# A change to a kernel

A Trainium2 kernel in Tile. Each change is traced through the code before it is run; then its result is given, and at the end why.

## The inputs

From the reference program:

~~~python
kernel_name = 'mk_gnn_resnorm_d4_gnn_r32_0a8a3d'
~~~

The reference program's inputs, by name, type and shape:

~~~text
x: float32 [3125, 256]
src: int32 [50000]
dst: int32 [50000]
edge_attr_10: float32 [50000, 10]
edge_attr_4: float32 [50000, 4]
L0_gnn_w_in: float32 [256, 256]
L0_gnn_b_in: float32 [256]
L0_gnn_ln1_g: float32 [2, 256]
L0_gnn_ln1_b: float32 [2, 256]
L0_gnn_ln2_g: float32 [2, 256]
L0_gnn_ln2_b: float32 [2, 256]
L0_gnn_wq: float32 [2, 256, 256]
L0_gnn_bq: float32 [2, 256]
L0_gnn_wk: float32 [2, 256, 256]
L0_gnn_bk: float32 [2, 256]
L0_gnn_wv: float32 [2, 256, 256]
L0_gnn_bv: float32 [2, 256]
L0_gnn_wo: float32 [2, 256, 256]
L0_gnn_bo: float32 [2, 256]
L0_gnn_w1: float32 [2, 256, 1024]
L0_gnn_b1: float32 [2, 1024]
L0_gnn_w2: float32 [2, 1024, 256]
L0_gnn_b2: float32 [2, 256]
L1_gnn_W: float32 [256, 64]
L1_gnn_Wl: float32 [4, 64]
L1_gnn_Wr: float32 [4, 64]
L1_gnn_b: float32 [64]
L2_gnn_W1: float32 [256, 256]
L2_gnn_b1: float32 [256]
L2_gnn_W2: float32 [256, 256]
L2_gnn_b2: float32 [256]
L2_gnn_a: float32 [1]
L3_gnn_w_00_0: float32 [64, 64]
L3_gnn_w_11_0: float32 [64, 64]
L3_gnn_w_01_1: float32 [64, 64]
L3_gnn_w_10_1: float32 [64, 64]
L3_gnn_fc_w1: float32 [10, 64]
L3_gnn_fc_w2: float32 [64, 1]
~~~

## The kernel

This version passes the check below. Parts that the changes do not touch are left out, as marked.

~~~python
import math
from contextlib import ExitStack
import concourse.bass as bass
import concourse.tile as tile
from concourse import mybir
from concourse.masks import make_identity
F32 = mybir.dt.float32
I32 = mybir.dt.int32
I16 = mybir.dt.int16
BF16 = mybir.dt.bfloat16
AF = mybir.ActivationFunctionType
ALU = mybir.AluOpType
AX = mybir.AxisListType
PSUM = bass.MemoryType.PSUM
DRAM = bass.MemoryType.DRAM
P = 128
D = 256
N = 3125
NN = 25
NP = NN * P
E = 50000
NT = 391
EP = NT * P
G = 5
NC = 16
TC = 25
CE = TC * P
H = 8
DH = D // H
FF = 1024
LAYERS = 2
H1, D1 = 4, 64
# ... lines 33 to 37 left out
NHI, NLO = NP // 64, 64
# ... lines 39 to 41 left out
CAP = S * P
SL = 8
W = 40
ER = 408
EL = ER * P
# ... lines 47 to 54 left out
RS = 1280
# ... lines 56 to 62 left out
class General:
    def __init__(self, ctx, tc, a, shared):
# ... lines 65 to 67 left out
        self.dram = ctx.enter_context(tc.tile_pool(name="dram", bufs=1, space=DRAM))
# ... lines 69 to 137 left out
    def sort(self, key_i, key_f, row_pool, tag):
# ... lines 139 to 141 left out
        with tc.tile_pool(name="so1", bufs=1) as cp:
# ... lines 143 to 148 left out
            ones = cp.tile([NHI, NLO], F32, name="ones")
# ... lines 150 to 189 left out
            before = cp.tile([P, NT], F32, name="before")
# ... lines 191 to 244 left out
    def order(self, table, width, span, tag):
        nc, k = self.nc, self.keep
        o = Order()
        o.rows = k.tile([P, NT, width], F32, name="rows_" + tag)
# ... lines 249 to 301 left out
    def edge_sums(self, o, table, width, load, mult, extra=None):
        nc, tc = self.nc, self.tc
        to = table[:EP, :].rearrange("(p j) f -> p j f", p=P)
        with tc.tile_pool(name="es", bufs=2) as sp, \
                tc.tile_pool(name="esk", bufs=2, space=PSUM) as pk, \
                tc.tile_pool(name="eso", bufs=3, space=PSUM) as po:
            for j0, n in GROUPS:
# ... lines 309 to 318 left out
                for i in range(n):
                    acc = po.tile([P, 512], F32, name="acc")
# ... lines 321 to 333 left out
    def node_sums(self, o, table, last, t, out, width, sbuf, psum):
# ... lines 335 to 339 left out
        acc = psum.tile([P, width], F32, name="carry")
# ... lines 341 to 344 left out
    def chunk_keys(self, o):
        nc, tc = self.nc, self.tc
        rows = self.dram.tile([NC * TC, P], F32, name="key_rows")
# ... lines 348 to 437 left out
    def qkv(self, l, h, s_self):
# ... lines 439 to 442 left out
        with tc.tile_pool(name="qkv1", bufs=1) as cp, tc.tile_pool(name="qkv", bufs=2) as sp, \
# ... lines 444 to 457 left out
            for t in range(NN):
# ... lines 459 to 476 left out
                scores = nc.vector.tensor_reduce(s_self[:, t, :], qk.rearrange("p (h d) -> p h d", d=DH),
                                                 AX.X, ALU.add)
        return (q_tab, k_tab, v_tab), scores
    def attention_block(self, l, h, s_self, tables, o, key_rows):
        nc, tc, a = self.nc, self.tc, self.a
        q_tab, k_tab, v_tab = tables
        scale = 1.0 / math.sqrt(DH)
        W = D + H
        sums = self.sums_table(f"att{l}", W + H, (W, -BIG))
        with ExitStack() as at:
            ep = at.enter_context(tc.tile_pool(name="att2", bufs=1))
# ... lines 488 to 528 left out
        with ExitStack() as at:
# ... lines 530 to 541 left out
            with tc.tile_pool(name="agg1", bufs=1) as gp, tc.tile_pool(name="agg", bufs=2) as sp, \
# ... lines 543 to 556 left out
                rz = gp.tile([P, NN, H], F32, name="rz")
# ... lines 558 to 622 left out
    def layer0(self, h, s_self, tables, o):
        nc, tc = self.nc, self.tc
        key_rows = self.chunk_keys(o)
        for l in range(LAYERS):
            if l:
                tables, _ = self.qkv(l, h, s_self)
# ... lines 629 to 642 left out
    def layer1(self, o):
        nc, tc, a = self.nc, self.tc, self.a
        W = D + H1
# ... lines 646 to 691 left out
        with tc.tile_pool(name="l1n1", bufs=1) as cp, tc.tile_pool(name="l1n", bufs=2) as sp, \
# ... lines 693 to 697 left out
            bf = b.rearrange("p h d -> p (h d)")
            mv = cp.tile([P, NN, 2], F32, name="mv_x")
            for t in range(NN):
                res = sp.tile([P, W], F32, name="res1")
                self.node_sums(o, sums, last, t, res, W, sp, pp)
                rz = sp.tile([P, H1], F32, name="rz1")
                nc.vector.tensor_scalar(rz, res[:, D:], 1e-12, None, op0=ALU.max)
                nc.vector.reciprocal(rz, rz)
                y = sp.tile([P, D], F32, name="y1")
# ... lines 707 to 710 left out
                neg = sp.tile([P, D], F32, name="neg")
# ... lines 712 to 732 left out
    def prelu(self, out, y, slope, sp):
        nc = self.nc
        neg = sp.tile([P, D], F32, name="neg2")
        nc.vector.tensor_scalar(neg, y, 0.0, slope, op0=ALU.min, op1=ALU.mult)
        nc.vector.scalar_tensor_tensor(out, y, 0.0, neg, op0=ALU.max, op1=ALU.add)
    def layer2(self, by_src, by_dst):
        nc, tc, a = self.nc, self.tc, self.a
        with tc.tile_pool(name="l2", bufs=1) as lp:
# ... lines 741 to 848 left out
    def run(self, out):
# ... lines 850 to 852 left out
        with tc.tile_pool(name="h", bufs=1) as hp:
            h = hp.tile([P, NN, D], F32, name="h")
            s_self = hp.tile([P, NN, H], F32, name="s_self")
            with tc.tile_pool(name="ed", bufs=1) as ep:
# ... lines 857 to 874 left out
                tables, scores = self.qkv(0, h, s_self)
# ... lines 876 to 898 left out
class Sorted(General):
# ... lines 900 to 946 left out
        for n, rows, dt in (("d", self.dst_rows, I16), ("s", self.src_rows, I32)):
# ... lines 948 to 952 left out
    def counts(self, k, cp, sp, raw):
# ... lines 954 to 965 left out
        nc.vector.scalar_tensor_tensor(code, d, float(NP), src, op0=ALU.mult, op1=ALU.add)
        more = cp.tile([P, NT], BF16, name="more")
        seen = cp.tile([P, NT], BF16, name="seen")
# ... lines 969 to 984 left out
        nc.vector.tensor_scalar(away, seen, 0.0, None, op0=ALU.is_gt)
        pad = cp.tile([P, NT], F32, name="pad")
        nc.vector.tensor_scalar(pad, d, float(NP), None, op0=ALU.is_ge)
        nc.vector.tensor_max(away, away, pad)
        behind = cp.tile([P, NT], F32, name="behind")
        nc.gpsimd.iota(behind, pattern=[[1, NT]], base=NP * NP, channel_multiplier=NT,
                       allow_small_or_imprecise_dtypes=True)
# ... lines 992 to 995 left out
    def clear(self, z, c):
        rows = self.mat[:NP * NP, :].rearrange("(p c) o -> p (c o)", p=P)
# ... lines 998 to 1000 left out
    def zeros(self):
        z = self.keep.tile([P, ZB], BF16, name="zmat")
        self.nc.vector.memset(z, 0.0)
        self.mat = self.dram.tile([NP * NP + EP, 1], BF16, name="mat")
        return z
    def fill(self, put, j, behind=None):
# ... lines 1007 to 1039 left out
    def load_qkv(self, l, cp):
# ... lines 1041 to 1055 left out
        def fold(pp):
            rows = cp.tile([P, D // P, P], F32, name="ln_rows")
# ... lines 1058 to 1067 left out
    def layernorm(self, sp, out, src, gain=None, bias=None):
        nc = self.nc
        mv = sp.tile([P, 2], F32, name="mv")
        self.stats(sp, src, mv)
        r = sp.tile([P, 1], F32, name="rstd")
        nc.scalar.activation(r, mv[:, 1:2], AF.Sqrt, bias=self.eps)
        nc.vector.reciprocal(r, r)
        nc.vector.tensor_scalar(out, src, mv[:, 0:1], r, op0=ALU.subtract, op1=ALU.mult)
        if gain is not None:
            nc.vector.tensor_mul(out, out, gain)
            nc.vector.tensor_add(out, out, bias)
# ... lines 1079 to 1087 left out
        nc.scalar.activation(out, src, AF.Identity, scale=r, bias=m)
# ... lines 1089 to 1115 left out
    def project_all(self, w, xs, wi, b, z, sp, ip, pp, mp, beside):
# ... lines 1117 to 1136 left out
        self.qkv_rows(w, NN - 1, last, sp, pp, mp)
        for t in range(NN - LATE, NN):
            self.edges_of(t)
    def scales(self, sp, mv, n):
        nc = self.nc
        r = sp.tile([P, GP], F32, name="rstd")
        nc.scalar.activation(r[:, :n], mv[:, :n, 1], AF.Sqrt, bias=self.eps)
        yield
        nc.vector.reciprocal(r[:, :n], r[:, :n])
# ... lines 1146 to 1148 left out
    def feed(self, hs, tiles, w, nxt, sp, hp, tp, mp):
        nc, n = self.nc, len(tiles)
        K = range(D // P)
        def turned(out, src):
            t = tp.tile([P, D // P, P], F32, name="xt_p")
            for k in K:
                nc.tensor.transpose(t[:, k, :], src[:, k * P:(k + 1) * P], self.ident)
            nc.scalar.copy(out, t)
# ... lines 1157 to 1159 left out
        r, m = yield from self.scales(sp, mv, n)
        xn = hp.tile([P, GP, D], F32, name="xn3")
        for i in range(n):
            nc.scalar.activation(xn[:, i, :], hs[:, i, :], AF.Identity, scale=r[:, i:i + 1], bias=m[:, i:i + 1])
        yield
        xt = hp.tile([P, D // P, GP, P], F32, name="xt2")
        for i in range(n):
            turned(xt[:, :, i, :], xn[:, i, :])
            yield
        hid = hp.tile([P, FF // P, GP * P], F32, name="hid")
        for f in range(FF // P):
            y_p = mp.tile([P, 2 * D], F32, name="mm")
# ... lines 1172 to 1174 left out
            nc.scalar.activation(hid[:, f, :n * P], y_p[:, :n * P], AF.Gelu, bias=w.b1[:, f:f + 1])
            yield
# ... lines 1177 to 1181 left out
        for i, u in enumerate(tiles):
            h = hs[:, i, :]
            nc.vector.tensor_add(h, h, w.b2)
            y_p = mp.tile([P, 2 * D], F32, name="mm")
            for f in range(FF // P):
                nc.tensor.matmul(y_p[:, :D], hid[:, f, i * P:(i + 1) * P], w.w2[:, f, :],
                                 start=(f == 0), stop=(f == FF // P - 1))
                if f == FF // P // 2 - 1:
                    yield
# ... lines 1191 to 1196 left out
            yield
        r, m = yield from self.scales(sp, mv, n)
        xn = hp.tile([P, GP, D], F32, name="xn3")
        for i, u in enumerate(tiles):
            nc.scalar.activation(xn[:, i, :], hs[:, i, :], AF.Identity, scale=r[:, i:i + 1], bias=m[:, i:i + 1])
            if nxt is None:
                nc.sync.dma_start(self.h[u * P:(u + 1) * P, :], xn[:, i, :])
        yield
        if nxt is None:
            l1 = self.l1
            for i, u in enumerate(tiles):
                xt = sp.tile([P, D // P, P], F32, name="xt")
                turned(xt, xn[:, i, :])
                yield
                y_p = mp.tile([P, 2 * D], F32, name="mm")
                for k in K:
                    nc.tensor.matmul(y_p[:, :D1 + 2 * H1], xt[:, k, :], l1.w[:, k, :], start=(k == 0), stop=(k == 1))
                yt_p = mp.tile([P, 2 * D], F32, name="mm")
# ... lines 1215 to 1219 left out
                nc.scalar.copy(yt, yt_p[:D1, :P])
                nc.sync.dma_start(l1.yt[:, u * P:(u + 1) * P], yt)
                yield
            return
        for i, u in enumerate(tiles):
            xt = sp.tile([P, D // P, P], F32, name="xt")
            turned(xt, xn[:, i, :])
            yield
            y = hp.tile([P, 3 * D], F32, name="qkv")
            for c0, c in ((0, 2 * D), (2 * D, D)):
                y_p = mp.tile([P, 2 * D], F32, name="mm")
# ... lines 1231 to 1233 left out
                if c0 == 0:
                    q = hp.tile([P, 3, D], BF16, name="q3")
                    nc.scalar.copy(q[:, 0, :], y[:, :D])
                yield
# ... lines 1238 to 1240 left out
            nc.scalar.copy(q[:, 1, :], rest)
# ... lines 1242 to 1246 left out
            yield
    def attend(self, l, qw):
        tc, a, plain = self.tc, self.a, self.nc
        nc = self.nc = InOrder(tc)
        scale = 1.0 / math.sqrt(DH)
        L, KV = D + H, 2 * D + H
        with ExitStack() as at:
            pool = lambda n, b, **k: at.enter_context(tc.tile_pool(name=n, bufs=b, **k))
            kp, op, ep, sp, hp = pool("kv", 7), pool("ohp", 3), pool("oht", 2), pool("sm", 2), pool("hidp", 1)
            qp, ap = pool("qe", 2, space=PSUM), pool("acc", 2, space=PSUM)
            ep2, tp = pool("te", 1, space=PSUM), pool("tp", 1, space=PSUM)
            mp = pool("mm", 2, space=PSUM)
            work, tiles, group, behind_all = [], {}, [], [None]
            def pump(n):
                while work and n:
                    try:
                        next(work[0])
                        n -= 1
                    except StopIteration:
                        work.pop(0)
            def fetch(t, i):
                if t < NN and i < len(self.parts_of(t)):
                    s0, n = self.parts_of(t)[i]
                    kv = kp.tile([P, PARTS[0][1], KV], F32, name="kv")
                    for s in range(n):
                        last = self.gather(kv[:, s, :2 * D], qw.kv, self.src[:, t, s0 + s:s0 + s + 1])
                    tiles[t].kv.append(kv)
                    behind_all[0] = last
                    return last
            def start(t):
# ... lines 1277 to 1282 left out
                s.keys = ep.tile([P, CAP], I16, name="keys", bufs=1)
# ... lines 1284 to 1288 left out
            def members(t):
# ... lines 1290 to 1292 left out
                s.oht = ep.tile([P, CAP], BF16, name="oht")[:, :s.n * P]
# ... lines 1294 to 1297 left out
            def scores(t):
                s = tiles[t]
                s.sc = sp.tile([P, S, H], F32, name="sc")[:, :s.n]
                for i, (h0, hn) in enumerate(self.parts_of(t)):
                    kv = s.kv[i]
                    for s0 in range(0, hn, 2):
                        n = min(2, hn - s0)
                        qe = qp.tile([P, 2, D], F32, name="qe")
                        for u in range(n):
                            for k in range(3):
                                nc.tensor.matmul(qe[:, u, :], s.slots[:, h0 + s0 + u, :], s.q[:, k, :],
                                                 start=(k == 0), stop=(k == 2))
                        nc.vector.tensor_mul(kv[:, s0:s0 + n, :D], kv[:, s0:s0 + n, :D], qe[:, :n, :])
                    nc.vector.tensor_reduce(s.sc[:, h0:h0 + hn, :],
                                            kv[:, :hn, :D].rearrange("p s (h d) -> p s h d", d=DH),
                                            AX.X, ALU.add)
                    if l == 0 and i == 0:
                        before = ep2.tile([P, S, 3 * H], F32, name="te")
                        nc.tensor.matmul(before[:, 0, :1], self.lower, self.deg[:, t:t + 1], start=True, stop=True)
                    if l == 0 and i == 1:
                        nc.vector.tensor_copy(self.row[:, t:t + 1], before[:, 0, :1])
                    pump(1)
                edges = self.scores[t % 2]
                nc.sync.dma_start(edges[:s.n * P, :].rearrange("(p s) h -> p s h", s=s.n), s.sc)
                behind = fetch(t + 1, 0) or behind_all[0]
                for c in range(FILLED[l] + t * FILL[l], FILLED[l] + (t + 1) * FILL[l]):
                    self.fill(self.put0[:, c:c + 1], c, behind)
                s.mine = sp.tile([P, W, H], F32, name="mine")
                behind_all[0] = nc.gpsimd.indirect_dma_start(
                    out=s.mine.rearrange("p w h -> p (w h)"), out_offset=None, in_=edges,
                    in_offset=bass.IndirectOffsetOnAxis(ap=self.row[:, t:t + 1], axis=0))
                s.vt = sp.tile([P, D], F32, name="vt")
                nc.sync.dma_start(s.vt, qw.kv[t * P:(t + 1) * P, D:])
            def maxima(t):
# ... lines 1332 to 1335 left out
                nc.vector.tensor_add(s.mine, s.mine, pen[:, :, None].to_broadcast([P, W, H]))
# ... lines 1337 to 1351 left out
                nc.scalar.activation(s.cs, s.cs, AF.Exp, scale=scale)
            def weights(t):
# ... lines 1354 to 1358 left out
                for i, (h0, hn) in enumerate(self.parts_of(t)):
                    nc.scalar.activation(s.kv[i][:, :hn, 2 * D:], s.sc[:, h0:h0 + hn, :], AF.Exp, scale=scale)
                for i, (h0, hn) in enumerate(self.parts_of(t)):
                    oh = op.tile([P, PARTS[0][1], P], F32, name="oh")
                    nc.vector.tensor_tensor(oh[:, :hn], self.iota[:, None, :].to_broadcast([P, hn, P]),
                                            self.key[:, t, h0:h0 + hn, None].to_broadcast([P, hn, P]),
                                            op=ALU.is_equal)
                    s.oh.append(oh)
            def values(t, i):
# ... lines 1368 to 1370 left out
                h0, hn = self.parts_of(t)[i]
                kv = s.kv[i]
                if i == 0:
                    s.acc = ap.tile([P, L], F32, name="acc")
                v = kv[:, :hn, D:2 * D].rearrange("p s (h d) -> p s h d", d=DH)
                nc.vector.tensor_mul(v, v, kv[:, :hn, 2 * D:, None].to_broadcast([P, hn, H, DH]))
                for u in range(hn):
                    nc.tensor.matmul(s.acc, s.oh[i][:, u, :], kv[:, u, D:], start=(h0 + u == 0), stop=(h0 + u == s.n - 1))
                fetch(t + 2, i + 1) if i + 1 < len(PARTS) else None
            def normal(t):
                s = tiles[t]
                rz = sp.tile([P, H], F32, name="rz")
                nc.vector.tensor_add(rz, s.cs, s.acc[:, D:])
                nc.vector.reciprocal(rz, rz)
                has = sp.tile([P, 1], F32, name="has")
                nc.vector.tensor_scalar(has, self.deg[:, t:t + 1], 0.0, None, op0=ALU.is_gt)
                nc.vector.tensor_scalar(rz, rz, has, None, op0=ALU.mult)
                head = [P, H, DH]
                vh = s.vt.rearrange("p (h d) -> p h d", d=DH)
                nc.vector.tensor_add(s.vt, s.vt, s.acc[:, :D])
                nc.vector.tensor_mul(vh, vh, rz[:, :, None].to_broadcast(head))
            def project(t):
                s = tiles[t]
                y_p = mp.tile([P, 2 * D], F32, name="mm")
# ... lines 1395 to 1397 left out
            def put(t, y_p):
                s = tiles.pop(t)
                nc.vector.tensor_add(s.h, s.h, w.bo)
                nc.vector.tensor_add(s.h, s.h, y_p[:, :D])
                group.append(t)
                if len(group) == GP or t >= NN - 3:
                    work.append(self.feed(s.hs[:, t % GP + 1 - len(group):], list(group), w, nxt, sp, hp, tp, mp))
                    if t < NN - 2:
                        work.extend(self.radial(sp, mp) for _ in range(2 if t < GP else 1))
# ... lines 1407 to 1415 left out
            for t in range(NN + 2):
# ... lines 1417 to 1424 left out
                if t < NN:
                    scores(t)
                    if t == 0:
                        fetch(1, 1)
                        fetch(1, 2)
                        w.fold(mp)
                    if t == 1:
                        nxt.fold(mp) if nxt else self.l1.fold(mp, tp)
                if 0 <= p < NN:
                    maxima(p)
                if 0 <= pp < NN:
# ... lines 1436 to 1440 left out
                    for k in range(D // P):
                        nc.tensor.transpose(t_p[:, k, :], s.vt[:, k * P:(k + 1) * P], self.ident)
                    nc.scalar.copy(s.at, t_p)
# ... lines 1444 to 1455 left out
                if 0 <= p < NN:
                    s = tiles[p]
                    vh = s.vt.rearrange("p (h d) -> p h d", d=DH)
                    nc.vector.tensor_mul(vh, vh, s.cs[:, :, None].to_broadcast([P, H, DH]))
# ... lines 1460 to 1463 left out
    def load_l1(self):
# ... lines 1465 to 1472 left out
        def fold(mp, tp):
            t = tp.tile([P, D // P, P], F32, name="xt_p")
            for k in range(D // P):
                nc.tensor.transpose(t[:D1, k, :], l1.w[:, k, :D1], self.ident)
            wt = wp.tile([D1, D // P, P], F32, name="l1_wt")
            nc.vector.tensor_copy(wt, t[:D1])
            p = mp.tile([P, 2 * D], F32, name="mm")
# ... lines 1480 to 1483 left out
    def layer0(self, qw):
        nc = self.nc
        self.scores = []
        z = self.wp.tile([P, H], F32, name="zs")
        nc.vector.memset(z, 0.0)
        for i in range(2):
            t = self.dram.tile([CAP + P, H], F32, name=f"scores{i}")
            nc.sync.dma_start(t[CAP:, :], z)
            self.scores.append(t)
# ... lines 1493 to 1495 left out
    def split(self, sp, parts, src, name="rest"):
        nc = self.nc
        nc.scalar.copy(parts[:, 0, :], src)
        r = sp.tile([P, parts.shape[-1]], F32, name=name)
        nc.vector.tensor_sub(r, src, parts[:, 0, :])
        nc.scalar.copy(parts[:, 1, :], r)
        nc.vector.tensor_sub(parts[:, 2, :], r, parts[:, 1, :])
    def layer1(self, parts):
        nc, tc, a = self.nc, self.tc, self.a
        A1 = D1 + 1
        mat = self.mat[:NP * NP, :].rearrange("(d s) o -> d (s o)", s=NP)
        with ExitStack() as at:
            pool = lambda n, b, **k: at.enter_context(tc.tile_pool(name=n, bufs=b, **k))
            cp = pool("l1c", 1)
            xe = cp.tile([P, NN, H1, A1], F32, name="xe")
            fe = cp.tile([P, NN, 2 * H1], F32, name="fe")
            b = cp.tile([P, H1, D1], F32, name="l1_b")
            vec = a["L1_gnn_b"]
            nc.sync.dma_start(b, bass.AP(tensor=vec.tensor, offset=vec.offset, ap=[[0, P], [0, H1], [1, D1]]))
            bf = b.rearrange("p h d -> p (h d)")
            l1 = self.l1
            er, xa = l1.er, l1.xa
            yt = cp.tile([D1, NP], F32, name="yt_s")
            for c in range(0, NP, 5 * P):
                nc.sync.dma_start(yt[:, c:c + 5 * P], l1.yt[:, c:c + 5 * P])
            wlb = cp.tile([D1, H1, P], F32, name="l1_wlb")
            nc.vector.tensor_copy(wlb, l1.wr[:, H1:, None].to_broadcast([D1, H1, P]))
            ones = cp.tile([P, 1], F32, name="l1_one")
            nc.vector.memset(ones, -1.0)
            top = cp.tile([P, 2 * H1], F32, name="l1_top")
            nc.vector.tensor_reduce(top, er.rearrange("p t h -> p h t"), AX.X, ALU.max)
            half = cp.tile([2 * H1, H1], F32, name="l1_half")
            nc.vector.tensor_sub(half, self.ident[:2 * H1, H1:2 * H1], self.ident[:2 * H1, :H1])
            nc.vector.tensor_scalar(half, half, 0.4, None, op0=ALU.mult)
            fr, mid = cp.tile([P, NN, H1], F32, name="fr"), cp.tile([P, H1], F32, name="l1_mid")
            with tc.tile_pool(name="l1f", bufs=1, space=PSUM) as fp:
                top_p = fp.tile([2 * H1, P], F32, name="top_p")
                nc.tensor.transpose(top_p, top, self.ident)
                most = cp.tile([2 * H1, 1], F32, name="l1_most")
                nc.vector.tensor_reduce(most, top_p, AX.X, ALU.max)
                rows = cp.tile([2 * H1, P], F32, name="l1_rows")
                nc.vector.tensor_copy(rows, most.to_broadcast([2 * H1, P]))
                mid_p = fp.tile([P, H1], F32, name="mid_p")
                nc.tensor.matmul(mid_p, rows, half, start=True, stop=True)
                nc.vector.tensor_copy(mid, mid_p)
            low = cp.tile([P, H1], F32, name="l1_low")
            nc.vector.tensor_scalar(low, mid, -1.0, None, op0=ALU.mult)
            for h in range(H1):
                nc.scalar.activation(fr[:, :, h], er[:, :, h], AF.Exp, scale=0.8, bias=mid[:, h:h + 1])
            nc.scalar.activation(fe, er, AF.Exp, scale=0.2)
            for h in range(H1):
                nc.vector.tensor_mul(xe[:, :, h, :], xa, fe[:, :, h:h + 1].to_broadcast([P, NN, A1]))
            lp, ep, mp, op, sp = pool("l1l", 2), pool("l1e", 4), pool("l1m", 4), pool("l1o", 1), pool("l1n", 2)
            ap, pp = pool("l1a", 1, space=PSUM), pool("l1t", 2, space=PSUM)
            def scores(s0, h0):
                el = lp.tile([P, 2, RS], F32, name="el")
                for h in range(2):
                    for c in range(s0, min(s0 + RS, NP), 512):
                        n = min(512, s0 + RS - c, NP - c)
                        e_p = pp.tile([P, 512], F32, name="r_p")
                        nc.tensor.matmul(e_p[:, :n], wlb[:, h0 + h, :], yt[:, c:c + n], start=True, stop=True)
# ... lines 1557 to 1569 stand in the diff
                        for c in range(0, R, 512):
                            acc = ap.tile([A1, 512], F32, name=f"acc{h - h0}_{c}")
                            accs[h, c] = acc
                    el = els.pop()
                    beside = self.edge_weights(sp, pp) if (s0, h0) == blocks[1] else iter(())
                    for t in range(NN):
                        if t == NN // 2 and (s0, h0) != blocks[-1]:
# ... lines 1577 to 1582 stand in the diff
                        nc.sync.dma_start(m[:, :R], mat[t * P:(t + 1) * P, s0:s0 + R])
                        for h in (h0, h0 + 1):
                            e = ep.tile([P, RS], F32, name="e")
                            nc.scalar.activation(e[:, :R], el[:, h - h0, :R], AF.Relu, scale=fr[:, t, h:h + 1],
                                                 bias=ones)
                            nc.vector.scalar_tensor_tensor(e[:, :R], e[:, :R], 1.0, m[:, :R],
                                                           op0=ALU.add, op1=ALU.mult)
                            for c in range(0, R, 512):
# ... lines 1591 to 1623 stand in the diff
        mat = self.mat[:NP * NP, :].rearrange("(d s) o -> d (s o)", s=NP)
        n = CT * P
        chunks = [(c * CT, CT) for c in range(NN // CT)]
        if last:
            alone = mp.tile([P, CT, n], BF16, name="m2t", bufs=3).rearrange("p c (x o) -> p (c x) o", o=P)
            nc.sync.dma_start(alone, mat[:, NP - P:].rearrange("(b p) o -> p b o", p=P))
            chunks[-1:] = [(NN - CT, CT - 1), (NN - 1, 1)]
# ... lines 1631 to 1656 stand in the diff
        nc, tc, a = self.nc, self.tc, self.a
        with ExitStack() as at:
            pool = lambda n, b, **k: at.enter_context(tc.tile_pool(name=n, bufs=b, **k))
            cp, mp, sp = pool("l2c", 1), pool("l2m", 8), pool("l2s", 2)
            ap, pp = pool("l2a", 1, space=PSUM), pool("l2p", 1, space=PSUM)
            slope = self.bcast(cp, a["L2_gnn_a"], 1, "slope")
            ws = [self.weight(cp, a[f"L2_gnn_W{n}"], f"l2_W{n}") for n in (1, 2)]
            bs = [self.bcast(cp, a[f"L2_gnn_b{n}"], D, f"l2_b{n}") for n in (1, 2)]
            mids = cp.tile([P, NN, 3, D], BF16, name="mids")
            num = cp.tile([P, NN, 5], F32, name="num2")
            out_inv = cp.tile([P, NN], F32, name="out_inv")
            def summed(acc, scale):
                y = sp.tile([P, D], F32, name="y2")
                nc.scalar.activation(y, acc[:, :D], AF.Copy, scale=scale)
                nc.vector.scalar_tensor_tensor(y, acc[:, D:], scale, y, op0=ALU.mult, op1=ALU.add)
                return y
            def tally(m, b, c):
                junk = sp.tile([P, 5 * P], BF16, name="junk2")
                nc.scalar.activation(junk, m, AF.Copy, accum_out=num[:, b, c:c + 1])
            for n in (0, 1):
                def to_dst(t, acc):
                    y = summed(acc, self.inv[:, t:t + 1])
                    yt = self.transposed(pp, sp, y, "yt2")
                    w_p = pp.tile([P, D], F32, name="w_p")
                    for k in range(D // P):
                        nc.tensor.matmul(w_p, yt[:, k, :], ws[n][:, k, :], start=(k == 0), stop=(k == 1))
                    self.split(sp, mids[:, t], w_p)
                def to_src(t, acc):
                    y = summed(acc, out_inv[:, t:t + 1])
                    nc.vector.tensor_add(y, y, bs[n])
                    if n == 0:
                        self.prelu(y, y, slope, sp)
                        self.split(sp, parts[:, t], y)
                        return
                    x = self.x[:, t, :]
                    nc.vector.tensor_add(y, y, x)
                    self.prelu(y, y, slope, sp)
                    nc.vector.tensor_add(y, y, x)
                    self.layernorm(sp, x, y)
                    self.l3_row(tab, t, sp)
                self.conv(True, parts, mp, ap, None if n else tally, to_dst)
                if n == 0:
# ... lines 1699 to 1702 left out
                    nc.vector.reciprocal(out_inv, out_inv)
                    nc.vector.tensor_mul(out_inv, out_inv, has)
                self.conv(False, mids, mp, ap, None, to_src, last=(n == 1))
    def load_edge_weights(self, cp):
# ... lines 1707 to 1715 left out
        ew.next = 0
        self.rows = self.dram.tile([EL, 4], F32, name="e_w4")
        self.ew = ew
    def radial(self, sp, mp):
        nc, a, ew, F = self.nc, self.a, self.ew, 64
        b0 = ew.next
        ew.next = b1 = min(b0 + RB, EB)
        if b0 == b1:
# ... lines 1724 to 1727 left out
        for u in range(RU):
            n = min(b1 - b0, NT - u * EB - b0)
            if n > 0:
                nc.sync.dma_start(emb[10 * u:10 * (u + 1), :n, :].rearrange("k b e -> k (b e)"),
                                  a["edge_attr_10"][:, (u * EB + b0) * P:(u * EB + b0 + n) * P])
        yield
        for b in range(b0, b1):
            p = mp.tile([P, 2 * D], F32, name="mm")
            nc.tensor.matmul(p[:, :RU * F], emb[:, b - b0, :], ew.w1.rearrange("k u f -> k (u f)"),
                             start=True, stop=True)
            hs = sp.tile([P, RU, F], F32, name="rad_h")
            nc.scalar.activation(hs.rearrange("p u f -> p (u f)"), p[:, :RU * F], AF.Silu,
                                 scale=1.0 / math.sqrt(10.0))
            nc.vector.tensor_mul(hs, hs, ew.w2[:, None, :].to_broadcast([P, RU, F]))
            nc.vector.tensor_reduce(ew.rad[:, :, b], hs, AX.X, ALU.add)
        yield
    def edge_weights(self, cp, pp):
        nc, a, rows = self.nc, self.a, self.rows
        assert self.ew.next == EB
        z = cp.tile([P, P, 4], F32, name="w4", bufs=1)
        nc.vector.memset(z[:ER - NT], 0.0)
        nc.sync.dma_start(rows[EP:, :].rearrange("(r p) i -> r p i", p=P), z[:ER - NT])
        rad = self.ew.rad.rearrange("p u b -> p (u b)")
        for c in range(LCH):
            n = min(P, NT - c * P)
            attr = cp.tile([P, P, 4], F32, name="attr")
            nc.sync.dma_start(attr[:, :n], a["edge_attr_4"][:, c * P:c * P + n, :])
            nc.vector.tensor_mul(attr[:, :n], attr[:, :n], rad[:, c * P:c * P + n, None].to_broadcast([P, n, 4]))
            tp = pp.tile([P, 2 * D], F32, name="r_p")
            tp = tp.rearrange("p (i e) -> p i e", i=4)
            for i in range(4):
                nc.tensor.transpose(tp[:n, i, :], attr[:, :n, i], self.ident)
            o = cp.tile([P, P, 4], F32, name="w4", bufs=1)
            nc.scalar.copy(o[:n].rearrange("r p i -> r i p"), tp[:n])
            nc.sync.dma_start(rows[c * P * P:(c * P + n) * P, :].rearrange("(r p) i -> r p i", p=P), o[:n])
            yield
    def l3_row(self, tab, t, sp):
# ... lines 1765 to 1767 left out
        nc.scalar.copy(y[:, M:].rearrange("p (m o) -> p o m", m=3),
                       self.x[:, t, M:].rearrange("p (o m) -> p o m", m=3))
        nc.sync.dma_start(tab[t * P:(t + 1) * P, :], y)
    def layer3(self, tab, out):
# ... lines 1772 to 1774 left out
        with ExitStack() as at:
# ... lines 1776 to 1779 left out
            for t in range(NN):
                n = self.wide(t)
                nc.sync.dma_start(w4[:, t, :n],
                                  self.rows[bass.ds(self.at[t], n * P), :].rearrange("(p s) k -> p s k", s=n))
# ... lines 1784 to 1796 left out
            for t in range(NN):
# ... lines 1798 to 1803 left out
                for s in range(last + 1):
                    ws = sp.tile([P, 4, P], F32, name="ws")
                    nc.vector.tensor_tensor(ws, oh[:, s, None, :].to_broadcast([P, 4, P]),
                                            w4[:, t, s, :, None].to_broadcast([P, 4, P]), op=ALU.mult)
# ... lines 1808 to 1813 left out
                nc.scalar.copy(sums[:, :2, :].rearrange("p a b -> p (a b)"), acc0)
                nc.scalar.copy(sums[:, 2:, :], acc1.rearrange("p m b c -> p m (b c)"))
                tp = pp.tile([P, 5, P], F32, name="tp3")
                for i in range(5):
                    nc.tensor.transpose(tp[:, i, :], sums[:, i, :], self.ident)
                st = sp.tile([P, 5, P], F32, name="st3")
                nc.scalar.copy(st, tp)
# ... lines 1821 to 1829 left out
                self.layernorm(sp, y, x)
                n = min(P, N - t * P)
                nc.sync.dma_start(out[t * P:t * P + n, :], y[:n, :])
    def prepare(self, rows, test):
        nc, tc = self.nc, self.tc
        self.h = self.dram.tile([NP, D], F32, name="h")
        with ExitStack() as at:
# ... lines 1837 to 1841 left out
            rows()
            for n in ("src_rows", "dst_rows", "e_src", "e_dst"):
                setattr(self, n, getattr(self.sh, n))
            ip, pp, mp = pool("ina", 1, space=PSUM), pool("inp", 2, space=PSUM), pool("inm", 2, space=PSUM)
            self.qw = self.load_qkv(0, cp)
            self.qw.fold(mp)
# ... lines 1848 to 1852 left out
            beside = self.counts(cp, pool("cn", 1), pool("cn2", 2), raw)
            self.project_all(self.qw, *pw, self.z, sp, ip, pp, mp, beside)
            for _ in beside:
                pass
# ... lines 1857 to 1860 left out
    def run(self, ctx, out):
# ... lines 1862 to 1874 left out
        self.l1.yt = self.dram.tile([D1, NP], F32, name="yt_d")
# ... lines 1876 to 1880 left out
        nc.vector.reciprocal(self.inv, self.inv)
        nc.vector.tensor_mul(self.inv, self.inv, has)
        tab = self.dram.tile([NP, D], F32, name="l3_tab")
        with tc.tile_pool(name="xp", bufs=1) as xp:
            self.x = xp.tile([P, NN, D], F32, name="x")
            with tc.tile_pool(name="parts", bufs=1) as pp:
                parts = pp.tile([P, NN, 3, D], BF16, name="parts")
                self.layer1(parts)
                self.layer2(parts, tab)
# ... lines 1890 to 1893 left out
    def tile(self, shape, dtype, name):
        return (self.mm if name == "mm" else self.small).tile(shape, dtype, name=name)
class Gnn:
    def __init__(self, ctx, tc, a):
# ... lines 1898 to 1901 left out
        self.dram = ctx.enter_context(tc.tile_pool(name="edram", bufs=1, space=DRAM))
        self.k = k
        sh.ident = k.tile([P, P], F32, name="ident")
        make_identity(nc, sh.ident)
# ... lines 1906 to 1913 left out
    def edge_rows(self):
# ... lines 1915 to 1918 left out
        with tc.tile_pool(name="er", bufs=1) as cp, tc.tile_pool(name="erp", bufs=1, space=PSUM) as pp:
            for n, rows, to, dt, fill in (("src", sh.src_rows, sh.e_src, I32, 0),
# ... lines 1921 to 1928 left out
                for c in range(LCH):
                    m = min(P, NT - c * P)
                    nc.tensor.transpose(tp[:m, c, :], kf[:, c * P:c * P + m], sh.ident)
# ... lines 1932 to 1944 left out
                nc.sync.dma_start(rows[:FRONT].rearrange("(r e) -> r e", r=1), front)
    def test(self, pp):
# ... lines 1947 to 1949 left out
        with tc.tile_pool(name="te", bufs=1) as cp:
# ... lines 1951 to 1957 left out
            _, nxt = shifted(1)
            _, far = shifted(W)
            ci, _ = shifted(CAP)
# ... lines 1961 to 1968 left out
            nc.vector.tensor_scalar(real, d, float(NP), None, op0=ALU.is_lt)
# ... lines 1970 to 1973 left out
            for n, v in (("td", di), ("tc", ci)):
# ... lines 1975 to 1977 left out
                tiles.append(i)
# ... lines 1979 to 1981 left out
            ones = cp.tile([P, 1], F32, name="ones1")
            nc.vector.memset(ones, 1.0)
            tot = pp.tile([P, 4, P], F32, name="rad_p")[:1, 0, :NN + 3]
            nc.tensor.matmul(tot, ones, num, start=True, stop=True)
# ... lines 1986 to 2006 left out
def _laid_out(inputs):
    import numpy as np
    arrays = {}
    for name, v in inputs.items():
        v = np.asarray(v)
        if name in ("src", "dst"):
            v = np.concatenate([v, np.full(EP - E, NP - 1, v.dtype)]).reshape(NT, P).T
        elif name == "edge_attr_4":
            v = np.concatenate([v, np.zeros((EP - E, 4), v.dtype)]).reshape(NT, P, 4).transpose(1, 0, 2)
        elif name == "edge_attr_10":
            v = np.concatenate([v, np.zeros((EP - E, 10), v.dtype)]).T
        elif name == "x":
            v = np.concatenate([v, np.zeros((NP - N, D), v.dtype)])
        elif name in ("L1_gnn_Wl", "L1_gnn_Wr"):
# ... lines 2021 to 2023 left out
def kernel(**inputs):
# ... lines 2025 to 2031 left out
    out = nc.dram_tensor("out", (N, D), F32, kind="ExternalOutput").ap()
# ... lines 2033 to 2035 left out
~~~

## The check

Each version is built for the chip and then run in the instruction-level simulator with its race detector on. The run must end, and the outputs must be finite and agree with the reference within bounds. A version can fail by a data race, a semaphore race, a deadlock, NaN or inf, wrong values, a read of memory that it has not written, or a refusal by the build. The simulator fills memory that was never written with NaN and refuses most reads of bytes that still belong to an earlier tile. Tile gives a tile its slot at its first write; tiles of one tag take their slots in the order in which the code first writes them, while other ready work may be reordered; a deadlock over slots is found when the kernel is built. The race detector takes semaphore waits and drains, with what follows from them, as order. Queue order serves between TensorE's matmuls and transposes, except in the row-tile case below; on another engine it does not order a compute instruction's write after an earlier compute instruction's read, whatever the distance. It also counts as data races, when nothing orders them, two engines on one PSUM bank and 32-partition quadrant, reads included; two matmuls from different row tiles of one tiling mode into one bank and quadrant; and two Pool instructions in which different Q7 cores both read or both write the same 16 partitions, the cores being counted from each operand's start partition. A wait on an engine's compute instruction covers its earlier compute instructions. Most reads of SBUF or PSUM bytes last written under another tensor's name are refused, padding included.

## Change 1, to the kernel above

~~~diff
--- before.py
+++ after.py
@@ -1557,13 +1557,37 @@
                         nc.scalar.activation(el[:, h, c - s0:c - s0 + n], e_p[:, :n], AF.Exp, scale=0.8,
                                              bias=low[:, h0 + h:h0 + h + 1])
                 return el
+            def finished(s0, ot):
+                pass
+            for u in range(s0 // P, min(s0 + RS, NP) // P):
+                r_p = pp.tile([P, 512], F32, name="r_p")[:, :H1 * A1].rearrange("p (h d) -> p h d", h=H1)
+                for h in range(H1):
+                    nc.tensor.transpose(r_p[:, h, :], ot[:, h, u * P - s0:(u + 1) * P - s0],
+                                        self.ident[:A1, :A1])
+                rz = sp.tile([P, H1], F32, name="rz1")
+                own = fe[:, u, H1:]
+                nc.vector.tensor_mul(rz, r_p[:, :, D1], own)
+                nc.vector.tensor_scalar(rz, rz, 1e-12, None, op0=ALU.max)
+                nc.vector.reciprocal(rz, rz)
+                nc.vector.tensor_mul(rz, rz, own)
+                y = sp.tile([P, D], F32, name="y1")
+                nc.vector.tensor_mul(y.rearrange("p (h d) -> p h d", d=D1), r_p[:, :, :D1],
+                                     rz[:, :, None].to_broadcast([P, H1, D1]))
+                nc.vector.tensor_add(y, y, bf)
+                neg = sp.tile([P, D], F32, name="neg")
+                nc.vector.tensor_scalar(neg, y, 0.0, None, op0=ALU.min)
+                nc.scalar.activation(neg, neg, AF.Exp)
+                nc.vector.scalar_tensor_tensor(y, y, 0.0, neg, op0=ALU.max, op1=ALU.add)
+                x = self.x[:, u, :]
+                nc.vector.scalar_tensor_tensor(y, y, -1.0, x, op0=ALU.add, op1=ALU.add)
+                self.layernorm(sp, x, y)
+                self.split(sp, parts[:, u], x)
+                yield
+            behind = iter(())
             blocks = [(s0, h0) for s0 in range(0, NP, RS) for h0 in range(0, H1, 2)]
             els = [scores(*blocks[0])]
             for s0 in range(0, NP, RS):
                 R = min(RS, N - s0)
-                ot = op.tile([A1, H1, RS], F32, name="ot")
-                if R < min(RS, NP - s0):
-                    nc.vector.memset(ot[:, :, R:NP - s0], 1.0)
                 for h0 in range(0, H1, 2):
                     accs = {}
                     for h in (h0, h0 + 1):
@@ -1577,6 +1601,8 @@
                             els.append(scores(*blocks[blocks.index((s0, h0)) + 1]))
                         if t % 5 == 2:
                             next(beside, None)
+                        if t % 2 == 1:
+                            next(behind, None)
                         if s0 == h0 == 0:
                             nc.sync.dma_start(self.x[:, t, :], self.h[t * P:(t + 1) * P, :])
                         m = mp.tile([P, RS], BF16, name="m1")
@@ -1591,33 +1617,19 @@
                                 n = min(512, R - c)
                                 nc.tensor.matmul(accs[h, c][:, :n], xe[:, t, h, :], e[:, c:c + n],
                                                  start=(t == 0), stop=(t == NN - 1))
+                    for _ in behind:
+                        pass
+                    if h0 == 0:
+                        ot = op.tile([A1, H1, RS], F32, name="ot")
+                        if R < min(RS, NP - s0):
+                            nc.vector.memset(ot[:, :, R:NP - s0], 1.0)
                     for h in (h0, h0 + 1):
                         for c in range(0, R, 512):
                             n = min(512, R - c)
                             nc.scalar.copy(ot[:, h, c:c + n], accs[h, c][:, :n])
-                for u in range(s0 // P, min(s0 + RS, NP) // P):
-                    r_p = pp.tile([P, 512], F32, name="r_p")[:, :H1 * A1].rearrange("p (h d) -> p h d", h=H1)
-                    for h in range(H1):
-                        nc.tensor.transpose(r_p[:, h, :], ot[:, h, u * P - s0:(u + 1) * P - s0],
-                                            self.ident[:A1, :A1])
-                    rz = sp.tile([P, H1], F32, name="rz1")
-                    own = fe[:, u, H1:]
-                    nc.vector.tensor_mul(rz, r_p[:, :, D1], own)
-                    nc.vector.tensor_scalar(rz, rz, 1e-12, None, op0=ALU.max)
-                    nc.vector.reciprocal(rz, rz)
-                    nc.vector.tensor_mul(rz, rz, own)
-                    y = sp.tile([P, D], F32, name="y1")
-                    nc.vector.tensor_mul(y.rearrange("p (h d) -> p h d", d=D1), r_p[:, :, :D1],
-                                         rz[:, :, None].to_broadcast([P, H1, D1]))
-                    nc.vector.tensor_add(y, y, bf)
-                    neg = sp.tile([P, D], F32, name="neg")
-                    nc.vector.tensor_scalar(neg, y, 0.0, None, op0=ALU.min)
-                    nc.scalar.activation(neg, neg, AF.Exp)
-                    nc.vector.scalar_tensor_tensor(y, y, 0.0, neg, op0=ALU.max, op1=ALU.add)
-                    x = self.x[:, u, :]
-                    nc.vector.scalar_tensor_tensor(y, y, -1.0, x, op0=ALU.add, op1=ALU.add)
-                    self.layernorm(sp, x, y)
-                    self.split(sp, parts[:, u], x)
+                behind = finished(s0, ot)
+            for _ in behind:
+                pass
     def conv(self, turned, parts, mp, ap, seen, done, last=False):
         nc = self.nc
         CT = 5
@@ -1631,26 +1643,30 @@
         for c, (t0, many) in enumerate(chunks):
             accs = []
             for i in range(many):
-                acc = ap.tile([P, 2 * D], F32, name=f"cv{i}")
+                acc = ap.tile([P, 2 * D], F32, name="cv", bufs=6)
                 accs.append(acc)
-            for b in range(NN):
+            for b0 in range(0, NN, CT):
+                rows = range(b0, b0 + CT)
                 if last and t0 == NN - 1:
-                    m = alone[:, b, :]
-                elif not turned:
-                    m = mp.tile([P, n], BF16, name="m2")
-                    nc.sync.dma_start(m[:, :many * P], mat[b * P:(b + 1) * P, t0 * P:(t0 + many) * P])
+                    ms = {b: alone[:, b, :] for b in rows}
+                elif turned:
+                    mt = mp.tile([P, CT, n], BF16, name="m2t", bufs=3)
+                    nc.sync.dma_start_transpose(mt, mat[c * n:(c + 1) * n, b0 * P:b0 * P + n])
+                    ms = {b: mt[:, b - b0, :] for b in rows}
                 else:
-                    if b % CT == 0:
-                        mt = mp.tile([P, CT, n], BF16, name="m2t", bufs=3)
-                        nc.sync.dma_start_transpose(mt, mat[c * n:(c + 1) * n, b * P:b * P + n])
-                    m = mt[:, b % CT, :]
+                    ms = {}
+                    for b in rows:
+                        ms[b] = m = mp.tile([P, n], BF16, name="m2", bufs=12)
+                        nc.sync.dma_start(m[:, :many * P], mat[b * P:(b + 1) * P, t0 * P:(t0 + many) * P])
                 if seen is not None:
-                    seen(m, b, c)
+                    for b in rows:
+                        seen(ms[b], b, c)
                 for i in range(many):
-                    block = m[:, i * P:(i + 1) * P]
-                    nc.tensor.matmul(accs[i], block, parts[:, b, :2, :].rearrange("p a f -> p (a f)"),
-                                     start=(b == 0), stop=False)
-                    nc.tensor.matmul(accs[i][:, :D], block, parts[:, b, 2, :], start=False, stop=(b == NN - 1))
+                    for b in rows:
+                        block = ms[b][:, i * P:(i + 1) * P]
+                        nc.tensor.matmul(accs[i], block, parts[:, b, :2, :].rearrange("p a f -> p (a f)"),
+                                         start=(b == 0), stop=False)
+                        nc.tensor.matmul(accs[i][:, :D], block, parts[:, b, 2, :], start=False, stop=(b == NN - 1))
             for i in range(many):
                 done(t0 + i, accs[i])
     def layer2(self, parts, tab):
~~~

### Trace

1. The diff, hunk by hunk.
 - Hunk 1 adds `def finished(s0, ot): pass`. After it come a `for u in range(s0 // P, ...)` loop holding the epilogue and a `yield`, then `behind = iter(())`. It touches `r_p`, `rz1`, `y1`, `neg`, `self.x` and `parts`. It also removes the early allocation of `ot`.
 - Hunk 2 adds `next(behind, None)` on odd `t`.
 - Hunk 3 drains `behind`, allocates `ot` at `h0 == 0`, deletes the old epilogue, and sets `behind = finished(s0, ot)`, which is drained at the end.
 - Hunk 4 rewrites the `conv` loops. Five accumulator tags `cv0`..`cv4` become one tag `cv` with 6 buffers, `m2` gets 12 buffers, and rows are grouped in fives with `i` outside `b`.

2. Indentation in hunk 1. `def finished(s0, ot):` stands at twelve spaces, inside `with ExitStack() as at:` of `layer1`. Its whole body is `pass`. The following `for u in range(s0 // P, min(s0 + RS, NP) // P):` also stands at twelve spaces, so it is a statement of `layer1` and not of `finished`. Its inner lines stand at sixteen spaces, and the last of them is `yield`.

3. What does a call of `finished` give? It returns None. `behind = finished(s0, ot)` would make `behind` None, and at the next block `next(behind, None)` with `t = 1` would raise a TypeError. Likewise, the misplaced `for u` reads `s0` before any assignment in `layer1`. The only assignments are the later `for s0 in range(0, NP, RS)`, which make it a local, and the `s0` of the list comprehension, which has its own scope. Both would be Python errors if the body ran. Whether it runs is the next question.

4. Does the body of `layer1` run? The `yield` belongs to the nearest enclosing function. The enclosing `for` is not inside `finished`, `scores` or any other nested def, so that function is `layer1`. Python then compiles `layer1` as a generator function, and calling it returns a generator object without executing a line. The caller in `run` is
 `self.layer1(parts)`
 `self.layer2(parts, tab)`.
 Nothing iterates the result of the first line and nothing stores it. The two Python errors of step 3 are therefore never reached, because the body never starts.

5. What work vanishes with it?
 - The loads `nc.sync.dma_start(self.x[:, t, :], self.h[t * P:(t + 1) * P, :])` for t = 0..24.
 - The layer norm that writes `self.x`.
 - `self.split(sp, parts[:, u], x)` for u = 0..24.
 - `self.edge_weights(sp, pp)`, the generator that fills `self.rows`.
 Each removed instruction takes its Tile waits along, and no other instruction waits on it, since dependencies come from the accesses traced. So no hang follows from the removal itself.

6. Who else writes `parts` before `layer2` reads it? It is created by `parts = pp.tile([P, NN, 3, D], BF16, name="parts")` directly before the two calls. Nothing stands between creation and the call of `layer1`. The first possible writer left is `self.split(self... parts[:, t], y)` in `to_src` of `layer2`, for `n == 0`. That runs in `self.conv(False, mids, ...)`, after `self.conv(True, parts, ...)`. (The exact printed line is `self.split(sp, parts[:, t], y)`.)

7. First reads of `parts`. In `conv(True, parts, mp, ap, tally, to_dst)` for n = 0, chunk c = 0 has t0 = 0 and many = 5, and b0 = 0 gives rows 0..4. The transposing DMA fills `mt` from `mat[0:640, 0:640]`. Then `nc.tensor.matmul(accs[0], block, parts[:, 0, :2, :]...)` with `start=True` reads 512 bf16 values per partition of `parts`. No instruction in the program has written them earlier. Either the tile holds no data at this point or its address still shows bytes of a former pool such as those of `attend`. Both are reads of memory the version has not written under that name.

8. The same test on `self.x` and `self.rows`. `self.x` comes from `xp.tile([P, NN, D], F32, name="x")`. Its first printed read is `nc.vector.tensor_add(y, y, x)` in `to_src` for n = 1, with its first write `self.layernorm(sp, x, y)` only afterwards. `self.rows[bass.ds(self.at[t], n * P), :]` in `layer3` reads DRAM that only `edge_weights` fills. Both are unwritten too, but met later.

9. `conv` on its own: PSUM. `acc` is [P, 512] F32, 2 KiB, one bank. Six buffers take 6 banks. Pool `l2p` has one buffer per tag. `w_p` takes one bank, and the tile inside `transposed` presumably one more; its line is left out. That would be 8 of 8 banks. With five old tags the sum was 7, so one more bank fits if `transposed` uses a single tag of one bank.

10. `conv`: can the slots lock up? Chunk 0 takes five of six slots. Chunk 1 takes the sixth for its first accumulator, and its second needs `done(0, accs[0])` of chunk 0, which is traced before it and reads only chunk 0's own accumulator. First writes come in order i = 0..4 inside the group b0 = 0. At b0 = 20 every accumulator gets b = 24 with `stop`. No cycle appears. For `m2`, a group holds 5 tiles of 12. For `m2t`, one tile per group out of 3.

11. `conv`: accumulation flags. For accumulator i, the matmul at b = 0 has `start=True` over 512 columns, so the bank's bits are cleared once and set on all columns. The second matmul into `[:, :D]` then adds. Each accumulator sits in its own bank, so interleaving by i clears nothing of another group, in line with the zero region of the Trainium skill's "PSUM — Partial Sum Buffer". Per accumulator the order of b stays 0..24.

12. `conv`: indices. The `turned` branch reads `mat[c * n:(c + 1) * n, b0 * P:b0 * P + n]` with n = 640. At c = 4, b0 = 20 it ends at 3200 = NP in both. For `last`, t0 = 24 uses `alone[:, b, :]` with many = 1, and t0 = 20 uses many = 4 and loads 512 columns. These close. `m2` grows from 8 × 1280 = 10240 to 12 × 1280 = 15360 bytes per partition. The whole SBUF sum cannot be formed from the printed lines.

13. Could a Python error stop the build before the read? The TypeError and the unbound `s0` need the body of `layer1`, closed by step 4. An unused generator raises nothing on disposal when it was never started. The `assert self.ew.next == EB` sits in a generator that is never created. The program goes on tracing through `layer2`.

14. Weighing. The certain fault on every schedule is that `layer1` emits nothing and `layer2`'s first matmul consumes `parts` unwritten. Unwritten `x` and `rows` rank behind it. NaN in the output would be the consequence if the read were let through, but the read comes first. The rewritten `conv` shows no fault beyond the unknown space sums. The forecast is a read of never-written memory, in the tile `parts`.

Verdict before the run: it reads memory that it has not written, or goes out of bounds (chance of passing: 2 in 100).

### Result

The version read memory that it had not written, or went out of bounds.

~~~text
RuntimeError: Attempt to read data for sbuf tensor parts_18430 (id: 2079) accessed memory that's potentially conflicting with
  - wqkv_2331 (line 1042, 
~~~

## Trying a fix

Steps 2, 4 and 7 found it: the tile `parts_18430` (id 2079) is the never-filled `parts`, and the conflict named is an earlier `wqkv_2331` (line 1042); the message is cut there. The epilogue and its `yield` must stand inside `finished`, so that `layer1` runs as a plain method.

~~~diff
--- before.py
+++ after.py
@@ -1559,29 +1559,28 @@
                 return el
             def finished(s0, ot):
-                pass
-            for u in range(s0 // P, min(s0 + RS, NP) // P):
-                r_p = pp.tile([P, 512], F32, name="r_p")[:, :H1 * A1].rearrange("p (h d) -> p h d", h=H1)
-                for h in range(H1):
-                    nc.tensor.transpose(r_p[:, h, :], ot[:, h, u * P - s0:(u + 1) * P - s0],
-                                        self.ident[:A1, :A1])
-                rz = sp.tile([P, H1], F32, name="rz1")
-                own = fe[:, u, H1:]
-                nc.vector.tensor_mul(rz, r_p[:, :, D1], own)
-                nc.vector.tensor_scalar(rz, rz, 1e-12, None, op0=ALU.max)
-                nc.vector.reciprocal(rz, rz)
-                nc.vector.tensor_mul(rz, rz, own)
-                y = sp.tile([P, D], F32, name="y1")
-                nc.vector.tensor_mul(y.rearrange("p (h d) -> p h d", d=D1), r_p[:, :, :D1],
-                                     rz[:, :, None].to_broadcast([P, H1, D1]))
-                nc.vector.tensor_add(y, y, bf)
-                neg = sp.tile([P, D], F32, name="neg")
-                nc.vector.tensor_scalar(neg, y, 0.0, None, op0=ALU.min)
-                nc.scalar.activation(neg, neg, AF.Exp)
-                nc.vector.scalar_tensor_tensor(y, y, 0.0, neg, op0=ALU.max, op1=ALU.add)
-                x = self.x[:, u, :]
-                nc.vector.scalar_tensor_tensor(y, y, -1.0, x, op0=ALU.add, op1=ALU.add)
-                self.layernorm(sp, x, y)
-                self.split(sp, parts[:, u], x)
-                yield
+                for u in range(s0 // P, min(s0 + RS, NP) // P):
+                    r_p = pp.tile([P, 512], F32, name="r_p")[:, :H1 * A1].rearrange("p (h d) -> p h d", h=H1)
+                    for h in range(H1):
+                        nc.tensor.transpose(r_p[:, h, :], ot[:, h, u * P - s0:(u + 1) * P - s0],
+                                            self.ident[:A1, :A1])
+                    rz = sp.tile([P, H1], F32, name="rz1")
+                    own = fe[:, u, H1:]
+                    nc.vector.tensor_mul(rz, r_p[:, :, D1], own)
+                    nc.vector.tensor_scalar(rz, rz, 1e-12, None, op0=ALU.max)
+                    nc.vector.reciprocal(rz, rz)
+                    nc.vector.tensor_mul(rz, rz, own)
+                    y = sp.tile([P, D], F32, name="y1")
+                    nc.vector.tensor_mul(y.rearrange("p (h d) -> p h d", d=D1), r_p[:, :, :D1],
+                                         rz[:, :, None].to_broadcast([P, H1, D1]))
+                    nc.vector.tensor_add(y, y, bf)
+                    neg = sp.tile([P, D], F32, name="neg")
+                    nc.vector.tensor_scalar(neg, y, 0.0, None, op0=ALU.min)
+                    nc.scalar.activation(neg, neg, AF.Exp)
+                    nc.vector.scalar_tensor_tensor(y, y, 0.0, neg, op0=ALU.max, op1=ALU.add)
+                    x = self.x[:, u, :]
+                    nc.vector.scalar_tensor_tensor(y, y, -1.0, x, op0=ALU.add, op1=ALU.add)
+                    self.layernorm(sp, x, y)
+                    self.split(sp, parts[:, u], x)
+                    yield
             behind = iter(())
             blocks = [(s0, h0) for s0 in range(0, NP, RS) for h0 in range(0, H1, 2)]
~~~

With `yield` inside `finished`, `layer1` runs and writes `parts`, `self.x` and `self.rows`. Each generator is drained before the single `ot` slot is taken again, and the last one before the pools close. PSUM in `layer1` stays at six accumulators plus two `r_p` banks. The risks are the SBUF and PSUM sums of `layer2`, with twelve `m2` buffers and six `cv` banks, since some of its tiles are left out. The build already got through `layer2` allocation, which speaks for it. Chance of passing: 88 in 100.

The patched version passed the check.

The run confirms that the version passes with the epilogue inside `finished`; the patched version was not run on a chip. The patch cures the fault, adds no wait of its own, and gives up nothing of the change: the epilogue of each `s0` but the last is still spread over the `t` loop of the next block, the last one is drained after the loops, and the `conv` rewrite stands. The run took both together, so neither is proven alone. The printed code shows no other place to mend.

## Why change 1 failed

A `yield` makes a generator of the nearest enclosing `def`, and a generator that nothing iterates emits nothing. The rule comes from the code (Python's generator rule), and the refusal from the checker's rule on reads of an earlier tile's bytes. Before the change the epilogue stood inline and `layer1` held no `yield`. That the reader is the first matmul is likely; the printed message names no instruction. A chip would be harmed as well: by the code, layer 1 is missing from the program and `layer2` would compute on leftovers (not run).

The trace in hindsight. Step 4 decided it, and steps 6 and 7 then named the right tile and the likely first read. Step 7 left two cases open, no data or a former pool's bytes; the message settles the second. Step 8's further unwritten reads, `self.x` and `self.rows`, are absent from the patched version, where the `layer1` body runs. Step 9 guessed one bank for the tile inside `transposed`, whose lines are left out, and step 12 could form no SBUF sum; the patched version keeps the `conv` rewrite unchanged, so both allocations fit in the build.

To carry over. When a block is moved into a nested generator, check that its `yield` is indented inside that inner def; one level out, the enclosing method becomes a generator, and a bare call to it emits nothing, so look for the tiles it alone fills.
